# A change to a kernel

A Trainium2 kernel in raw Bass. Each change is traced through the code before it is run; then its result is given, and at the end why.

## The inputs

The reference program's inputs, by name, type and shape:

~~~text
L0_attn_x: float32 [4, 512, 128]
L0_attn_Wq: float32 [128, 128]
L0_attn_bq: float32 [128]
L0_attn_Wk: float32 [128, 128]
L0_attn_bk: float32 [128]
L0_attn_Wv: float32 [128, 128]
L0_attn_bv: float32 [128]
L0_attn_Wl: float32 [128, 128]
L0_attn_bl: float32 [128]
L0_attn_Wo: float32 [128, 128]
L0_attn_bo: float32 [128]
L0_ffn_W_r: float32 [128, 128]
L0_ffn_W_k: float32 [128, 128]
L0_ffn_W_v: float32 [128, 128]
L0_ffn_mu_r: float32 [128]
L0_ffn_mu_k: float32 [128]
~~~

## The kernel

This version passes the check below. Parts that the changes do not touch are left out, as marked.

~~~python
import concourse.bass as bass
from concourse import mybir
from contextlib import ExitStack
def sandwich_kernel(nc, x, Wq, bq, Wk, bk, Wv, bv, Wl, bl, Wo, bo, W_r, W_k, W_v, mu_r, mu_k, out):
    fp32 = mybir.dt.float32
    bf16 = mybir.dt.bfloat16
    u32 = mybir.dt.uint32
    ALU = mybir.AluOpType
    ACT = mybir.ActivationFunctionType
    AX = mybir.AxisListType
    ds = bass.ds
    NB, T, E = x.shape
    H = 16
    D = E // H
    P = 128
    NT = T // P
    GH = 4
    NG = H // GH
    BLK = NG * NT
    LEAD = 6
    PARTS = 3
    ROWS = PARTS * PARTS * D
    KEXP = ROWS + PARTS
    PAD = 64
    QUAD = 32
    SCALE = float(D) ** -0.5
# ... lines 27 to 29 left out
    with ctx:
        def sb(name, shape, dt=fp32):
            return ctx.enter_context(nc.sbuf_tensor(name, shape, dt))
        def pb(name, shape, dt=fp32):
            return ctx.enter_context(nc.psum_tensor(name, shape, dt))
        def sem(name):
            return ctx.enter_context(nc.semaphore(name))
        q_scr = nc.dram_tensor("q_scr", [NB, PARTS, D, H, T], bf16, kind="Internal").ap()
        k_scr = nc.dram_tensor("k_scr", [NB, D, PARTS, H, T], bf16, kind="Internal").ap()
# ... lines 39 to 42 left out
        w_T = sb("w_T", [P, 5, E])
        T_WK, T_WV, T_WR, T_WKF, T_WVF = range(5)
# ... lines 45 to 54 left out
        one = sb("one", [P, 1])
# ... lines 56 to 58 left out
        warm = sb("warm", [P, T], bf16)
# ... lines 60 to 65 left out
        xhT = sb("xhT", [P, 2, T])
        qf = sb("qf", [P, T])
        qr = sb("qr", [P, T])
        qp = sb("qp", [P, 2, PARTS, T], bf16)
        kf = sb("kf", [P, T])
        kr = sb("kr", [P, T])
        kp = sb("kp", [P, 2, PARTS, T], bf16)
        v_st = sb("v_st", [P, NB, NT * H * D])
        QS = [sb(f"QS{g}", [P, GH, T], bf16) for g in range(NG)]
        KS = [sb(f"KS{g}", [P, GH, T], bf16) for g in range(NG)]
        Vg = sb("Vg", [P, NG, NT, GH, QUAD])
        mx = sb("mx", [P, 2, GH * NT])
        mr = sb("mr", [P, 2, GH * NT])
        MC = GH * NT
        mm = sb("mm", [P, P], bf16)
        mmT = sb("mmT", [PARTS * MC, P], bf16)
        pT = sb("pT", [P, 2, GH, T])
        o_sb = sb("o_sb", [P, T])
        rsum = sb("rsum", [P, NT, GH])
        oq = sb("oq", [P, NT, H, D])
        oT = sb("oT", [P, T])
# ... lines 87 to 99 left out
        nm_1 = sb("nm_1", [P, NT])
        nb_1 = sb("nb_1", [P, NT])
        x1h = sb("x1h", [P, NT, E])
        xs = sb("xs", [P, 1 + T])
        dx = sb("dx", [P, T])
        xr = sb("xr", [P, T])
        xk = sb("xk", [P, T])
# ... lines 107 to 113 stand in the diff
        ve_f = sb("ve_f", [P, NT])
        rs_f = sb("rs_f", [P, NT])
        nm_f = sb("nm_f", [P, NT])
        nb_f = sb("nb_f", [P, NT])
        zf = sb("zf", [P, NT, E])
        out_sb = sb("out_sb", [P, NT, E])
# ... lines 120 to 123 left out
        psA = pb("psA", [P, 2, 2, T])
        psB = pb("psB", [P, 2, T])
        psO = pb("psO", [P, T])
        psM = pb("psM", [P, T])
        psM_b = psM[:, :].bitcast(bf16)
# ... lines 129 to 136 left out
        s_wtc = sem("s_wtc")
# ... lines 138 to 159 left out
        k_tak = sem("k_tak")
        k_r1 = sem("k_r1")
        k_p1 = sem("k_p1")
        k_p2 = sem("k_p2")
        v_rdy = sem("v_rdy")
        v_tak = sem("v_tak")
        q_wr = [sem(f"q_wr{b}") for b in range(NB)]
        k_wr = [sem(f"k_wr{b}") for b in range(NB)]
        ld = [sem(f"ld{g}") for g in range(NG)]
        LW = 1 + PARTS
        vg_rdy = sem("vg_rdy")
        a_rdy = sem("a_rdy")
        a_max = sem("a_max")
        m_p0 = sem("m_p0")
        m_r1 = sem("m_r1")
        m_p1 = sem("m_p1")
        m_p2 = sem("m_p2")
        m_rdy = sem("m_rdy")
# ... lines 178 to 204 left out
        x1T_tak = sem("x1T_tak")
        d_rdy = sem("d_rdy")
        xk_rdy = sem("xk_rdy")
        xr_rdy = sem("xr_rdy")
        kf_rdy = sem("kf_rdy")
        kf_tak = sem("kf_tak")
# ... lines 211 to 218 stand in the diff
        f_ve = sem("f_ve")
        f_rs = sem("f_rs")
        f_nm = sem("f_nm")
        f_nb = sem("f_nb")
        f_z = sem("f_z")
        out_rdy = sem("out_rdy")
# ... lines 225 to 239 left out
        z_1st = sem("z_1st")
        z_1ve = sem("z_1ve")
        z_1rs = sem("z_1rs")
        z_1h = sem("z_1h")
        z_xT = sem("z_xT")
        z_xs = sem("z_xs")
# ... lines 246 to 255 stand in the diff
        z_fve = sem("z_fve")
        z_frs = sem("z_frs")
        z_fc = sem("z_fc")
        z_out = sem("z_out")
        z_wr = sem("z_wr")
        z_bank = {"on": (psA[:, 0, 0, :], psA[:, 0, 1, :]), "oT": (psA[:, 1, 0, :], psA[:, 1, 1, :]),
                  "y": (psB[:, 0, :], psB[:, 1, :]), "x1T": (psM[:, :], psO[:, :])}
        z_bank.update({"r": z_bank["on"], "kf": z_bank["oT"], "f": z_bank["y"]})
        def z_cols(u):
            return slice(HALF * P * u, HALF * P * (u + 1))
        def z_tiles(u):
            return range(HALF * u, HALF * (u + 1))
        JOBS = [("F", "on-1", on_tak, NG, 0), ("M", "m1", m_tak, NG, 2), ("F", "oT", oT_tak, 1, 0),
                ("F", "y", y_tak, 1, 0), ("N", "on0", on_tak, NG, 1), ("M", "m2", m_tak, NG, 3),
                ("F", "x1T", x1T_tak, 1, 0), ("N", "on1", on_tak, NG, 2), ("M", "m3", m_tak, NG, 4),
                ("F", "r", r_tak, 1, 0), ("F", "kf", kf_tak, 1, 0), ("F", "f", f_tak, 1, 0),
                ("L", "m4", m_tak, NG, 5), ("N", "on2", on_tak, NG, 3)]
        PE_AT = {"on-1": (2, 1), "m1": (2, 4), "oT": (3, 0), "y": (3, 3), "on0": (5, 1), "m2": (6, 2),
                 "x1T": (8, 4), "on1": (9, 1), "m3": (10, 3), "r": (10, 4), "kf": (11, 3),
                 "f": (13, 0), "m4": (14, 3), "on2": (15, 0)}
        ACT_AT = {"o-1": (1, 1), "m1": (3, 0), "oT": (3, 1), "o0": (5, 0), "m2": (7, 0), "x1T": (9, 0),
                  "o1": (9, 0), "m3": (10, 1), "r": (11, 0), "kf": (12, 0), "o2": (13, 0),
# ... lines 278 to 284 stand in the diff
            have = [j for j in JOBS if not (first and j[0] == "F") and not (last and j[0] == "L")]
            at = [j[1] for j in have].index(job)
            if not at:
                return (m_tak, 1) if first else (on_tak, b * NG - 1)
            _, _, taken, a, c = have[at - 1]
            return taken, b * a + c
# ... lines 291 to 293 left out
        def score_bank(n, i, last):
            if last and n >= TAIL and i >= 2:
                return psA[:, 0, i - 2, :]
# ... lines 297 to 299 left out
        def _(sp):
            def load_x(b):
                sp.dma_start(x_all[:, b, :].rearrange("p (t c) -> p t c", t=NT),
                             x[b, :, :].rearrange("(t p) c -> p t c", p=P)).then_inc(s_xin[b], 16)
            load_x(0)
            for i, w in ((WK, Wk), (WV, Wv), (WL, Wl), (WQ, Wq)):
                sp.dma_start(w_in[:, i, :], w[:, :]).then_inc(s_w[i], 16)
            load_x(1)
            for i, v in ((V_BQ, bq), (V_BK, bk), (V_BV, bv), (V_BL, bl), (V_MR, mu_r), (V_MK, mu_k)):
                sp.dma_start(vec[:, i:i + 1], v.rearrange("(p a) -> p a", a=1)).then_inc(s_vec, 16)
            sp.dma_start(bo_row[:, :], bo.rearrange("(a n) -> a n", a=1)).then_inc(s_vec, 16)
            def write_part(b, i, scr, parts, made, written):
                sp.wait_ge(made, 2 * b + 2 if i == 0 else b + 1)
                sp.dma_start(scr.rearrange("d h n -> h d n"), parts[:, b % 2, i, :])\
                    .then_inc(written[b], 16)
            def write_q(b, i):
                write_part(b, i, q_scr[b, i, :, :, :], qp, (q_tak, q_p1, q_p2)[i], q_wr)
            def write_k(b, i):
                write_part(b, i, k_scr[b, :, i, :, :], kp, (k_tak, k_p1, k_p2)[i], k_wr)
            def write_parts(b):
# ... lines 320 to 325 stand in the diff
                             src.rearrange("a i d h n -> (a i d) (h n)").unsqueeze(1)
                             .broadcast_to([PARTS * D, PARTS, GH * T])).then_inc(ld[g], 16)
            def load_k(b, g):
                src = k_scr[ds(b, 1), :, :, GH * g:GH * (g + 1), :]
                for i in range(PARTS):
                    r = PARTS * D * i
                    sp.dma_start(KS[g][r:r + PARTS * D, :, :].rearrange("p h n -> p (h n)"),
                                 src.rearrange("a d j h n -> (a d j) (h n)")).then_inc(ld[g], 16)
            def put_maxima(n, g):
                sp.wait_ge(m_tak, n + 1)
                sp.dma_start(QS[g][ROWS:KEXP, :, :].rearrange("p h n -> p (h n)"),
                             mmT[:, :]).then_inc(m_in, 16)
            def store(b):
                sp.wait_ge(out_rdy, b + 1)
                sp.dma_start(out[ds(b, 1), :, :].rearrange("a (t p) c -> (a p) t c", p=P),
                             out_sb[:, :, :]).then_inc(out_wr, 16)
            for b in range(2, NB):
                load_x(b)
            for i in range(PARTS):
                write_k(0, i)
# ... lines 346 to 354 stand in the diff
            load_q(0, 1)
            for i in range(1, PARTS):
                write_q(1, i)
                write_k(1, i)
            for g in range(2, NG):
                load_k(0, g)
                load_q(0, g)
# ... lines 362 to 364 left out
            for b in range(1, NB):
                sp.wait_ge(q_wr[b], 16 * PARTS)
                sp.wait_ge(k_wr[b], 16 * PARTS)
            def batch(b, first, last):
                for g in range(NG):
                    if g < NG - 1 or not last:
                        put_maxima(b * NG + (g + 1), (g + 1) % NG)
                    if not last:
                        sp.wait_ge(b_rdy, b * (BLK * GH) + GH * NT * (g + 1))
                        load_q(b + 1, g)
                        load_k(b + 1, g)
# ... lines 376 to 378 left out
            with sp.Fori(1, NB - 1) as i:
                batch(i, False, False)
            batch(NB - 1, False, True)
            for u in range(2):
                sp.wait_ge(z_out, u + 1)
                sp.dma_start(out[NB - 1, z_cols(u), :].rearrange("(t p) c -> p t c", p=P),
                             out_sb[:, HALF * u:HALF * (u + 1), :]).then_inc(z_wr, 16)
            sp.wait_ge(out_wr, 16 * (NB - 1))
            sp.wait_ge(z_wr, 16 * 2)
        @block.gpsimd
        def _(pool):
# ... lines 390 to 398 left out
            for dst, value in ((neghalf, -0.5), (eps, EPS), (one, 1.0), (minus, -1.0)):
                last = nc.gpsimd.memset(dst[:, :], value)
            link(last)
            def copy(dst, src, free):
                return nc.gpsimd.tensor_tensor(dst, src, one[:, :].broadcast_to([P, free]), ALU.mult)
            def rstd_x(b):
                pool.wait_ge(x_st, (b + 1) * (2 * NT))
                nc.gpsimd.tensor_tensor(ve_x[:, b, :], mv_x[:, b, :, 1], eps[:, :],
                                        ALU.add).then_inc(x_ve, 1)
                pool.wait_ge(x_ve, b + 1)
                nc.gpsimd.tensor_tensor(rs_x[:, b, :], ve_x[:, b, :], neghalf[:, :],
                                        ALU.pow).then_inc(x_rs, 1)
            def scale_and_shift(b, stats, mv, ve, rs, nm, nb, v_sem, r_sem, m_sem, b_sem):
                pool.wait_ge(stats, (b + 1) * (2 * NT))
                nc.gpsimd.tensor_tensor(ve[:, :], mv[:, :, 1], eps[:, :], ALU.add).then_inc(v_sem, 1)
                nc.gpsimd.tensor_tensor(nm[:, :], mv[:, :, 0], minus[:, :], ALU.mult).then_inc(m_sem, 1)
# ... lines 415 to 418 left out
                nc.gpsimd.tensor_tensor(nb[:, :], nm[:, :], rs[:, :], ALU.mult).then_inc(b_sem, 1)
# ... lines 420 to 430 left out
            def v_group(b, g, first):
# ... lines 432 to 434 left out
                nc.gpsimd.tensor_tensor(Vg[:, g, :, :, 0:D], v[:, :, GH * g:GH * (g + 1), :],
                                        one[:, :].unsqueeze(2).unsqueeze(3).broadcast_to([P, NT, GH, D]),
                                        ALU.mult).then_inc(vg_rdy, 1)
            def split_maxima(n, g):
# ... lines 439 to 442 left out
                copy(mm[:, 0:MC], m, MC).then_inc(m_p0, 1)
# ... lines 444 to 446 left out
                copy(mm[:, MC:2 * MC], r, MC).then_inc(m_p1, 1)
# ... lines 448 to 450 left out
            def pad(g):
                nc.gpsimd.memset(KS[g][PAD:KEXP, :, :].rearrange("p h n -> p (h n)").bitcast(u32),
# ... lines 453 to 455 left out
            rstd_x(0)
            pool.wait_ge(x_rs, 1)
            for g in range(NG):
                pad(g)
            link(nc.gpsimd.memset(ones_row[:, :], 1.0))
            rstd_x(1)
            pool.wait_ge(x_rs, 2)
            link(nc.gpsimd.memset(mm[:, :], 0.0))
# ... lines 464 to 471 stand in the diff
            split_qk(2)
            split_maxima(0, 0)
            split_qk(3)
            def batch(b, first, last):
                if not first:
                    v_group(b, NG - 1, False)
# ... lines 478 to 486 left out
                if not first:
                    scale_and_shift(b - 1, x1_st, mv_1, ve_1, rs_1, nm_1, nb_1, x1_ve, x1_rs, x1_nm,
                                    x1_nb)
                    normalise_rows(b - 1, x1, x1h, rs_1, nb_1, x1_nb, x1_h, None)
                    subtract_previous(b - 1)
                if not last:
# ... lines 493 to 499 stand in the diff
                    split_maxima(b * NG + 4, 0)
                if not first:
                    finish(b - 1)
            def normalise_rows(e, src, dst, rs, nb, shifts, done, before):
                pool.wait_ge(shifts, e + 1)
                if before is not None and later(e):
                    pool.wait_ge(before, e)
                nc.gpsimd.tensor_tensor(idle_p[:, :], one[:, :], one[:, :], ALU.mult)
                for t in range(NT):
                    last = nc.gpsimd.tensor_scalar(dst[:, t, :], src[:, t, :], rs[:, t:t + 1],
                                                   nb[:, t:t + 1], ALU.mult, ALU.add)
                last.then_inc(done, 1)
            def add_x(e):
                pool.wait_ge(y_z, e + 1)
                nc.gpsimd.tensor_tensor(x1[:, :, :].rearrange("p t c -> p (t c)"),
                                        x_all[:, ds(e, 1), :].rearrange("p a n -> p (a n)"),
                                        zy[:, :, :].rearrange("p t c -> p (t c)"),
                                        ALU.add).then_inc(x1_rdy, 1)
            def subtract_previous(e):
# ... lines 519 to 528 stand in the diff
                                        ALU.mult).then_inc(ka_rdy, 1)
            def finish(e):
                scale_and_shift(e, f_st, mv_f, ve_f, rs_f, nm_f, nb_f, f_ve, f_rs, f_nm, f_nb)
                normalise_rows(e, f_sb, zf, rs_f, nb_f, f_nb, f_z, out_rdy)
                pool.wait_ge(f_z, e + 1)
                if later(e):
                    pool.wait_ge(out_wr, e * 16)
                nc.gpsimd.tensor_tensor(out_sb[:, :, :], x1[:, :, :], zf[:, :, :],
                                        ALU.add).then_inc(out_rdy, 1)
# ... lines 538 to 541 left out
            def z_rstd(u, stats, mv, ve, rs, v_sem, r_sem):
                h = slice(HALF * u, HALF * (u + 1))
                pool.wait_ge(stats, 2 * HALF * (u + 1))
                nc.gpsimd.tensor_tensor(ve[:, h], mv[:, h, 1], eps[:, h], ALU.add).then_inc(v_sem, 1)
# ... lines 546 to 551 left out
            for u in range(2):
                pool.wait_ge(z_relu, u + 1)
                nc.gpsimd.tensor_tensor(kact[:, z_cols(u)], krelu[:, z_cols(u)], krelu[:, z_cols(u)],
                                        ALU.mult).then_inc(z_ka, 1)
# ... lines 556 to 558 left out
        def _(act):
# ... lines 560 to 562 left out
            nc.scalar.copy(w_T[:, 0:2, :].rearrange("p a n -> p (a n)"), psA[:, 0, 0, 0:2 * E])\
                .then_inc(s_wtc, 1)
            def scale_x(t):
                act.wait_ge(x_c, t // 2 + 1)
                act.wait_ge(x_rs, 1)
                nc.scalar.activation(xh[:, 0, t, :], xh[:, 0, t, :], ACT.Identity,
                                     scale=rs_x[:, 0, t:t + 1]).then_inc(x_ha, 1)
# ... lines 570 to 572 left out
            nc.scalar.copy(w_kl[:, :, :].rearrange("p a n -> p (a n)"), psA[:, 1, 0, 0:2 * E])\
                .then_inc(s_wklc, 1)
            def take_xT(b):
# ... lines 576 to 578 left out
                nc.scalar.copy(xhT[:, b % 2, :], psB[:, 0, :]).then_inc(xT_tak, 1)
            def take_parts(b, ps, full, parts, bias, ready, r1, taken, written):
# ... lines 581 to 583 left out
                if b >= 2:
                    act.wait_ge(written[b - 2], 16 * PARTS)
                nc.scalar.activation(full[:, :], ps[:, :], ACT.Identity, bias=bias).then_inc(taken, 1)
                nc.scalar.activation(parts[:, b % 2, 0, :], ps[:, :], ACT.Identity,
                                     bias=bias).then_inc(taken, 1)
            def take_q(b):
                take_parts(b, psO, qf, qp, vec[:, V_BQ:V_BQ + 1], q_rdy, q_r1, q_tak, q_wr)
            def take_k(b):
                take_parts(b, psM, kf, kp, b_kl[:, 0:1], k_rdy, k_r1, k_tak, k_wr)
            def second_part(b, rest, parts, r1, p1):
                act.wait_ge(r1, b + 1)
                nc.scalar.copy(parts[:, b % 2, 1, :], rest[:, :]).then_inc(p1, 1)
            def take_v(b):
                act.wait_ge(v_rdy, b + 1)
                nc.scalar.copy(v_st[:, b, :], psB[:, 1, :]).then_inc(v_tak, 1)
            def take_first_part(ps, parts, bias, ready, taken):
                act.wait_ge(ready, 1)
                nc.scalar.activation(parts[:, 0, 0, :], ps[:, :], ACT.Identity,
                                     bias=bias).then_inc(taken, 2)
            take_xT(0)
            act.wait_ge(s_bklc, 2)
            take_first_part(psM, kp, b_kl[:, 0:1], k_rdy, k_tak)
            take_first_part(psO, qp, vec[:, V_BQ:V_BQ + 1], q_rdy, q_tak)
            second_part(0, kr, kp, k_r1, k_p1)
            second_part(0, qr, qp, q_r1, q_p1)
            take_v(0)
# ... lines 610 to 616 stand in the diff
                    act.wait_ge(m_in, n * 16)
                nc.scalar.copy(mmT[:, :], bank[0:PARTS * MC, 0:P]).then_inc(m_tak, 1)
            take_xT(1)
            act.wait_ge(s_bo, 1)
            for t in range(NT):
                last = nc.scalar.copy(bout[:, t, :], psA[:, 1, 1, 0:E])
            last.then_inc(s_boc, 1)
            def take_first_maxima(_):
                take_maxima(0, psB[:, 0, :].bitcast(bf16))
            def second_q(b):
                second_part(b, qr, qp, q_r1, q_p1)
            def second_k(b):
# ... lines 629 to 636 stand in the diff
                if later(n):
                    act.wait_ge(on_rdy, n)
                nc.scalar.copy(o_sb[:, :], psO[:, :]).then_inc(o_tak, 1)
            def take_oT(e):
                act.wait_ge(oT_rdy, e + 1)
                nc.scalar.copy(oT[:, :], psM[:, :]).then_inc(oT_tak, 1)
            def take_x1T(e):
                act.wait_ge(x1T_rdy, e + 1)
                nc.scalar.copy(xs[:, 1:1 + T], psM[:, :]).then_inc(x1T_tak, 1)
            def take_kf(e):
                act.wait_ge(kf_rdy, e + 1)
# ... lines 648 to 654 stand in the diff
                    act.wait_ge(pv_done, b * BLK + (n - 1))
                nc.scalar.activation(pT[:, n % 2, i, :], score_bank(n, i, last), ACT.Exp,
                                     scale=SCALE).then_inc(e_rdy, 1)
            def batch(b, first, last):
                for n in range(BLK):
                    take_results(b, n, 0, first, last)
# ... lines 661 to 665 left out
            def take_results(b, n, half, first, last):
                here = [name for name in ACT_AT if ACT_AT[name] == (n, half)]
                for g in range(-1, NG - 1):
                    if f"o{g}" in here and not (g < 0 and first):
                        take_o(b * NG + g)
                for g in range(1, NG + 1):
                    if f"m{g}" in here and not (g == NG and last):
# ... lines 673 to 675 left out
                if "oT" in here:
                    take_oT(b - 1)
                if "x1T" in here:
                    take_x1T(b - 1)
                if "r" in here:
                    take_r(b - 1)
                if "kf" in here:
# ... lines 683 to 687 left out
            for u in range(2):
                act.wait_ge(z_oT, u + 1)
                nc.scalar.copy(oT[:, z_cols(u)], z_bank["oT"][u][:, z_cols(u)]).then_inc(z_oTc, 1)
            def z_take_x1T(u):
                act.wait_ge(z_xT, u + 1)
                nc.scalar.copy(xs[:, 1 + HALF * P * u:1 + HALF * P * (u + 1)],
# ... lines 694 to 705 stand in the diff
                                     ACT.Relu).then_inc(z_relu, 1)
# ... lines 707 to 716 stand in the diff
                for t in z_tiles(u):
                    last = nc.scalar.activation(zf[:, t, :], f_sb[:, t, :], ACT.Identity, scale=-1.0,
                                                bias=mv_f[:, t, 0:1])
                last.then_inc(z_fc, 1)
        @block.vector
        def _(dve):
# ... lines 723 to 734 left out
            def x_normalise(b):
                dve.wait_ge(x_rs, b + 1)
                for t in range(NT):
                    last = nc.vector.tensor_scalar(xh[:, b, t, :], x_all[:, b, E * t:E * (t + 1)],
                                                   mv_x[:, b, t, 0:1], rs_x[:, b, t:t + 1],
                                                   ALU.subtract, ALU.mult)
                last.then_inc(x_h, 1)
            def first_rest(ps, bias, rest, parts, taken, r1):
                dve.wait_ge(taken, 2)
                nc.vector.scalar_tensor_tensor(out=rest[:, :], in0=ps[:, :], scalar=bias,
                                               in1=parts[:, 0, 0, :], op0=ALU.add,
# ... lines 746 to 757 left out
            for t in (0, 2):
                nc.vector.tensor_scalar(xh[:, 0, t, :], x_all[:, 0, E * t:E * (t + 1)],
                                        mv_x[:, 0, t, 0:1], rs_x[:, 0, t:t + 1],
                                        ALU.subtract, ALU.mult).then_inc(x_h0, 1)
# ... lines 762 to 764 left out
            nc.vector.tensor_tensor(b_kl[:, 0:1], psA[:, 1, 1, 0:1], vec[:, V_BL:V_BL + 1],
                                    ALU.add).then_inc(s_bklc, 1)
            nc.vector.tensor_tensor(b_kl[:, 1:2], psA[:, 1, 1, 1:2], vec[:, V_BL:V_BL + 1],
                                    ALU.add).then_inc(s_bklc, 1)
            dve.wait_ge(s_bklc, 2)
            first_rest(psM, b_kl[:, 0:1], kr, kp, k_tak, k_r1)
            first_rest(psO, vec[:, V_BQ:V_BQ + 1], qr, qp, q_tak, q_r1)
            third_part(kr, kp, k_p1, k_p2)
            third_part(qr, qp, q_p1, q_p2)
            x_normalise(1)
            nc.vector.tensor_copy(bvl_wide[:, :], b_kl[:, 1:2].broadcast_to([P, P])).then_inc(s_wide, 1)
# ... lines 776 to 781 stand in the diff
                    dve.wait_ge(m_p2, group - 1)
                c = NT * h + 2 * u
                nc.vector.tensor_reduce(out=mx[:, g % 2, c:c + 2], in_=psA[:, u, :, :],
                                        axis=AX.X, op=ALU.max).then_inc(a_max, 1)
            def normalise(n, g, oq_read):
                dve.wait_ge(on_rdy, n + 1)
                o = psM[:, :].rearrange("p (t h c) -> p t h c", t=NT, h=GH)
                nc.vector.reciprocal(rsum[:, :, :], o[:, :, :, D]).then_inc(o_rec, 1)
                dve.wait_ge(o_rec, n + 1)
                if oq_read is not None:
                    dve.wait_ge(oT_rdy, oq_read)
                nc.vector.tensor_tensor(oq[:, :, GH * g:GH * (g + 1), :], o[:, :, :, 0:D],
                                        rsum[:, :, :].unsqueeze(3).broadcast_to([P, NT, GH, D]),
                                        ALU.mult).then_inc(on_tak, 1)
# ... lines 796 to 803 stand in the diff
                                        bout[:, :, :].rearrange("p t c -> p (t c)"),
                                        ALU.add).then_inc(y_tak, 1)
                dve.wait_ge(y_tak, e + 1)
            def y_stats(e, first):
                src, to = (lambda t: ysb[:, t, :]), (y_st, e)
                if first:
# ... lines 810 to 816 left out
                    tile_stats(src, st_1, to, range(HALF))
                else:
                    stats(src, st_1, mv_1, to, range(HALF, NT))
            def mix(e, dst, mu, s):
                dve.wait_ge(d_rdy, e + 1)
                nc.vector.scalar_tensor_tensor(out=dst[:, :], in0=dx[:, :], scalar=vec[:, mu:mu + 1],
# ... lines 823 to 831 stand in the diff
                if first:
# ... lines 833 to 842 stand in the diff
                    g, h = ahead // GH % NG, ahead % GH
                    for u in range(2):
                        if ahead < BLK or not last:
                            maxima(b * NG + ahead // GH, b * BLK + ahead, g, h, u,
                                   u == 0 and (ahead >= 2 * GH or not first))
                        after_maxima(b, n, u, first)
                    if last and n == BLK - LEAD:
                        last_weights()
            def last_weights():
                for i, (mu, w) in enumerate(((V_MR, T_WR), (V_MK, T_WKF))):
                    nc.vector.tensor_scalar(w_mix[:, 2 * i, :], w_T[:, w, :], vec[:, mu:mu + 1], None,
                                            ALU.mult).then_inc(z_w, 1)
                nc.vector.tensor_scalar(w_mix[:, 4, :], w_T[:, T_WVF, :], -1.0, None,
                                        ALU.mult).then_inc(z_w, 1)
# ... lines 857 to 860 left out
                for i, w in enumerate((T_WR, T_WKF)):
                    nc.vector.tensor_tensor(w_mix[:, 2 * i + 1, :], w_T[:, w, :], w_mix[:, 2 * i, :],
# ... lines 863 to 870 left out
            def after_maxima(b, n, u, first):
                here = [name for name in DVE_AT if DVE_AT[name] == (n, u)]
                for g in range(-1, NG - 1):
                    if f"on{g}" in here and not (g < 0 and first):
# ... lines 875 to 878 left out
                if "y" in here:
                    take_y(e)
                for half in range(2):
                    if f"y_stats{half}" in here:
                        y_stats(e, half == 0)
                    if f"x1_stats{half}" in here:
                        x1_stats(e, half == 0)
                if "xr" in here:
# ... lines 887 to 895 stand in the diff
                    if f"f_stats{half}" in here:
                        f_stats(e, half == 0)
            batch(0, True, False)
            with dve.Fori(1, NB - 1) as i:
                batch(i, False, False)
            batch(NB - 1, False, True)
            e = NB - 1
            def z_normalise(u):
                dve.wait_ge(z_on, u + 1)
                h = slice(HALF * u, HALF * (u + 1))
                o = z_bank["on"][u][:, z_cols(u)].rearrange("p (t h c) -> p t h c", t=HALF, h=GH)
                nc.vector.reciprocal(rsum[:, h, :], o[:, :, :, D]).then_inc(z_rec, 1)
                dve.wait_ge(z_rec, u + 1)
                nc.vector.tensor_tensor(oq[:, h, GH * (NG - 1):H, :], o[:, :, :, 0:D],
                                        rsum[:, h, :].unsqueeze(3).broadcast_to([P, HALF, GH, D]),
                                        ALU.mult).then_inc(z_oq, 1)
# ... lines 912 to 917 left out
            def z_y(u):
                return lambda t: z_bank["y"][u][:, E * t:E * (t + 1)]
            def z_take_y(u):
                dve.wait_ge(z_yp, u + 1)
                z_stats(u, z_y(u), st_y, mv_y, z_yst)
            def z_scale_add(u, src, rs, other, dst, scales, done):
                dve.wait_ge(scales, u + 1)
                for t in z_tiles(u):
                    last = nc.vector.scalar_tensor_tensor(out=dst[:, t, :], in0=src(t),
                                                          scalar=rs[:, t:t + 1], in1=other(t),
                                                          op0=ALU.mult, op1=ALU.add)
                last.then_inc(done, 1)
            def z_take_x1(u):
# ... lines 931 to 933 left out
            def z_write(u):
                dve.wait_ge(z_fc, u + 1)
                z_scale_add(u, lambda t: zf[:, t, :], rs_f, lambda t: x1[:, t, :], out_sb, z_frs, z_out)
            def z_normalise_x1(u):
                dve.wait_ge(z_1rs, u + 1)
                for t in z_tiles(u):
# ... lines 940 to 955 stand in the diff
            for u in range(2):
# ... lines 957 to 963 stand in the diff
            z_take_f(1)
            dve.wait_ge(out_wr, 16 * (NB - 1))
            z_write(0)
            z_write(1)
        @block.tensor
        def _(pe):
            def keep_warm(count, bank=psA[:, 1, 0, :]):
# ... lines 971 to 975 left out
            for j, i in ((T_WK, WK), (T_WV, WV), (T_WR, WR), (T_WKF, WKF), (T_WVF, WVF)):
                pe.wait_ge(s_w[i], 16)
                bank, c = (0, j) if j < 2 else (1, j - 2)
                nc.tensor.transpose(psA[:, 0, bank, E * c:E * (c + 1)], w_in[:, i, :],
                                    ident[:, :]).then_inc(s_wt, 1)
            def product_by_tile(lhs, rhs, ready):
                for t in range(NT):
                    last = nc.tensor.matmul(psM[:, E * t:E * (t + 1)], lhs[:, P * t:P * (t + 1)], rhs,
                                            start=True, stop=True)
                last.then_inc(ready, 1)
            def transposes(src, ready):
                for t in range(NT):
                    last = nc.tensor.transpose(psM[:, P * t:P * (t + 1)], src(t), ident[:, :])
# ... lines 989 to 1005 left out
            def job_k(e):
# ... lines 1007 to 1011 left out
                nc.tensor.matmul(psM[:, :], w_kl[:, 0, :], xhT[:, e % 2, :], start=True, stop=True)\
# ... lines 1013 to 1035 left out
            def job_kf(e):
                pe.wait_ge(xk_rdy, e + 1)
                nc.tensor.matmul(psM[:, :], w_T[:, T_WKF, :], xk[:, :], start=True, stop=True)\
                    .then_inc(kf_rdy, 1)
            def job_r(e):
                pe.wait_ge(xr_rdy, e + 1)
                product_by_tile(xr, w_T[:, T_WR, :], r_rdy)
# ... lines 1043 to 1051 stand in the diff
                score = nc.tensor.matmul(psA[:, u, j, :], QS[g][0:ROWS, h, P * t:P * (t + 1)],
                                         KS[g][0:ROWS, h, :], start=True, stop=True)
                if j == 1:
                    score.then_inc(a_rdy, 1)
            def scores_for_exponentials(b, n, i, later_tile, last):
                g, t = n // NT, n % NT
                if t == 0 and i == 0:
# ... lines 1059 to 1062 left out
                elif last and (n > TAIL or n == TAIL and i >= 2):
                    pe.wait_ge(e_rdy, b * (BLK * GH) + (n * GH + i - 3))
                elif later_tile:
                    pe.wait_ge(e_rdy, b * (BLK * GH) + (n * GH + i - 1))
                nc.tensor.matmul(score_bank(n, i, last), KS[g][0:KEXP, i, P * t:P * (t + 1)],
                                 QS[g][0:KEXP, i, :], start=True, stop=True).then_inc(b_rdy, 1)
            def times_v(b, n, later_group):
# ... lines 1070 to 1074 left out
                pe.wait_ge(e_rdy, b * (BLK * GH) + GH * (n + 1))
                for i in range(GH):
# ... lines 1077 to 1079 left out
            pe.wait_ge(s_wtc, 1)
            pe.wait_ge(s_w[WL], 16)
            for j in range(2):
                nc.tensor.matmul(psA[:, 1, 0, E * j:E * (j + 1)], w_T[:, T_WK + j, :], w_in[:, WL, :],
# ... lines 1084 to 1087 left out
            for j in range(2):
                nc.tensor.matmul(psA[:, 1, 1, j:j + 1], w_in[:, WL, :], vec[:, V_BK + j:V_BK + j + 1],
# ... lines 1090 to 1100 left out
            nc.tensor.matmul(psA[:, 1, 1, 0:E], bvl_wide[:, :], w_in[:, WO, :], start=True, stop=False)
            nc.tensor.matmul(psA[:, 1, 1, 0:E], ones_row[:, :], bo_row[:, :], start=False,
                             stop=True).then_inc(s_bo, 1)
            job_q(1)
            job_k(1)
            job_v(1)
            keep_warm(4)
            pe.wait_ge(s_wtc, 3)
            LEAD_JOBS = {(0, 0): (("xT", 2),),
                         (1, 0): (("q", 2),),
# ... lines 1111 to 1117 stand in the diff
                    if a == 0 and u == 1:
                        pe.wait_ge(s_boc, 1)
                    if a == GH and u == 1:
# ... lines 1121 to 1127 stand in the diff
            pe.wait_ge(m_tak, 1)
            def batch(b, first, last):
                def jobs(n, place):
                    for kind, name, _, _, _ in JOBS:
                        if PE_AT[name] == (n, place) and not (first and kind == "F") \
                                and not (last and kind == "L"):
                            pe.wait_ge(*job_before(b, name, first, last))
                            run_job(name)
                def run_job(name):
                    if name.startswith("on"):
                        job_on(b * NG + int(name[2:]))
                    elif name.startswith("m"):
# ... lines 1140 to 1143 left out
                for n in range(BLK):
                    ahead = n + LEAD
                    def for_maxima(u, j):
                        if ahead < BLK or not last:
                            scores_for_maxima(b + ahead // BLK, b * BLK + ahead, ahead // GH % NG,
                                              ahead % GH, u, j)
# ... lines 1150 to 1180 left out
            def z_transposes(u, bank, src, ready):
                for t in z_tiles(u):
                    last = nc.tensor.transpose(z_bank[bank][u][:, P * t:P * (t + 1)], src(t), ident[:, :])
                last.then_inc(ready, 1)
            def z_product_by_tile(u, bank, *terms, ready):
                for t in z_tiles(u):
                    for i, (lhs, rhs) in enumerate(terms):
                        last = nc.tensor.matmul(z_bank[bank][u][:, E * t:E * (t + 1)], lhs(t), rhs,
# ... lines 1189 to 1194 left out
            def z_bias_y(u):
                nc.tensor.matmul(z_bank["y"][u][:, z_cols(u)], ones_row[:, :],
                                 w_cen[0:1, 1, :].unsqueeze(1).broadcast_to([1, HALF, E]),
                                 start=True, stop=False)
            def z_product_y(u):
                for t in z_tiles(u):
                    last = nc.tensor.matmul(z_bank["y"][u][:, E * t:E * (t + 1)],
# ... lines 1202 to 1219 left out
            def z_product_k(u):
                for i in range(2):
                    c = HALF * P * u + (1 - i)
                    last = nc.tensor.matmul(z_bank["kf"][u][:, z_cols(u)], w_mix[:, 2 + i, :],
# ... lines 1224 to 1255 left out
~~~

## The check

Each version is built for the chip and then run in the instruction-level simulator with its race detector on. The run must end, and the outputs must be finite and agree with the reference within bounds. A version can fail by a data race, a semaphore race, a deadlock, NaN or inf, wrong values, a read of memory that it has not written, or a refusal by the build. The simulator fills memory that was never written with NaN and refuses most reads of bytes that still belong to an earlier tile. The race detector takes semaphore waits and drains, with what follows from them, as order. Queue order serves between TensorE's matmuls and transposes, except in the row-tile case below; on another engine it does not order a compute instruction's write after an earlier compute instruction's read, whatever the distance. It also counts as data races, when nothing orders them, two engines on one PSUM bank and 32-partition quadrant, reads included; two matmuls from different row tiles of one tiling mode into one bank and quadrant; and two Pool instructions in which different Q7 cores both read or both write the same 16 partitions, the cores being counted from each operand's start partition. A wait on an engine's compute instruction covers its earlier compute instructions. Most reads of SBUF or PSUM bytes last written under another tensor's name are refused, padding included.

## Change 1, to the kernel above

~~~diff
--- before.py
+++ after.py
@@ -107,7 +107,6 @@
         krelu = sb("krelu", [P, T])
         kact = sb("kact", [P, T])
         er = sb("er", [P, NT * E])
-        rr = sb("rr", [P, NT * E])
         f_sb = sb("f_sb", [P, NT, E])
         st_f = sb("st_f", [P, NT, 6])
         mv_f = sb("mv_f", [P, NT, 2])
@@ -211,8 +210,6 @@
         ka_rdy = sem("ka_rdy")
         r_rdy = sem("r_rdy")
         r_tak = sem("r_tak")
-        r_add = sem("r_add")
-        r_rec = sem("r_rec")
         f_rdy = sem("f_rdy")
         f_tak = sem("f_tak")
         f_st = sem("f_st")
@@ -246,10 +243,8 @@
         z_r = sem("z_r")
         z_kf = sem("z_kf")
         z_er = sem("z_er")
-        z_add = sem("z_add")
         z_relu = sem("z_relu")
         z_ka = sem("z_ka")
-        z_gate = sem("z_gate")
         z_fp = sem("z_fp")
         z_f = sem("z_f")
         z_fst = sem("z_fst")
@@ -278,7 +273,7 @@
                   "m4": (15, 0)}
         DVE_AT = {"on-1": (2, 0), "y": (3, 1), "y_stats0": (3, 1), "y_stats1": (3, 1), "on0": (5, 1),
                   "x1_stats0": (6, 1), "x1_stats1": (6, 1), "xr": (9, 1), "on1": (9, 1), "xk": (10, 1),
-                  "gate0": (11, 0), "gate1": (11, 0), "gate2": (11, 1), "gate3": (12, 1), "f": (13, 1),
+                  "f": (13, 1),
                   "f_stats0": (13, 1), "on2": (15, 0), "f_stats1": (15, 1)}
         JOBS.sort(key=lambda j: PE_AT[j[1]])
         def job_before(b, job, first, last):
@@ -320,6 +315,18 @@
                 for i in range(PARTS):
                     write_q(b, i)
                     write_k(b, i)
+            def load_heads(b, g, h):
+                for i in range(PARTS):
+                    r = PARTS * D * i
+                    sp.dma_start(KS[g][r:r + PARTS * D, h:h + 2, :].rearrange("p h n -> p (h n)"),
+                                 k_scr[b, :, :, GH * g + h:GH * g + h + 2, :]
+                                 .rearrange("d j h n -> (d j) (h n)")).then_inc(ld[g], 16)
+                if h == 0:
+                    sp.wait_ge(q_wr[b], 16 * PARTS)
+                sp.dma_start(QS[g][0:ROWS, h:h + 2, :].rearrange("p h n -> p (h n)"),
+                             q_scr[b, :, :, GH * g + h:GH * g + h + 2, :]
+                             .rearrange("i d h n -> (i d) (h n)").unsqueeze(1)
+                             .broadcast_to([PARTS * D, PARTS, 2 * T])).then_inc(ld[g], 16)
             def load_q(b, g):
                 src = q_scr[ds(b, 1), :, :, GH * g:GH * (g + 1), :]
                 sp.dma_start(QS[g][0:ROWS, :, :].rearrange("p h n -> p (h n)"),
@@ -346,9 +353,8 @@
                 write_q(0, i)
             sp.wait_ge(s_pad, NG)
             sp.wait_ge(k_wr[0], 16 * PARTS)
-            load_k(0, 0)
-            sp.wait_ge(q_wr[0], 16 * PARTS)
-            load_q(0, 0)
+            load_heads(0, 0, 0)
+            load_heads(0, 0, 2)
             write_q(1, 0)
             write_k(1, 0)
             load_k(0, 1)
@@ -464,8 +470,8 @@
             link(nc.gpsimd.memset(Vg[:, :, :, :, D:D + 1], 1.0))
             link(nc.gpsimd.memset(xs[:, 0:1], 0.0))
             rstd_x(2)
+            rstd_x(3)
             split_qk(1)
-            rstd_x(3)
             pool.wait_ge(v_tak, 1)
             for g in range(NG):
                 v_group(0, g, True)
@@ -493,7 +499,6 @@
                     v_group(b + 1, 1, False)
                 split_maxima(b * NG + 3, 3)
                 if not first:
-                    add_one(b - 1)
                     square(b - 1)
                 if not last:
                     v_group(b + 1, 2, False)
@@ -519,10 +524,6 @@
                 pool.wait_ge(x1T_tak, e + 1)
                 nc.gpsimd.tensor_tensor(dx[:, :], xs[:, 1:1 + T], xs[:, 0:T],
                                         ALU.subtract).then_inc(d_rdy, 1)
-            def add_one(e):
-                pool.wait_ge(r_tak, e + 1)
-                nc.gpsimd.tensor_tensor(rr[:, :], er[:, :], one[:, :].broadcast_to([P, NT * E]),
-                                        ALU.add).then_inc(r_add, 1)
             def square(e):
                 pool.wait_ge(kf_tak, e + 1)
                 nc.gpsimd.tensor_tensor(kact[:, :], krelu[:, :], krelu[:, :],
@@ -610,7 +611,8 @@
             act.wait_ge(s_wt, 5)
             nc.scalar.copy(w_T[:, 2:4, :].rearrange("p a n -> p (a n)"), psA[:, 0, 1, 0:2 * E])\
                 .then_inc(s_wtc, 1)
-            nc.scalar.copy(w_T[:, 4, :], psA[:, 0, 1, 2 * E:3 * E]).then_inc(s_wtc, 1)
+            nc.scalar.activation(w_T[:, T_WVF, :], psA[:, 0, 1, 2 * E:3 * E], ACT.Identity,
+                                 scale=0.5).then_inc(s_wtc, 1)
             def take_maxima(n, bank=psM_b):
                 act.wait_ge(m_rdy, n + 1)
                 if later(n):
@@ -629,8 +631,8 @@
                 second_part(b, kr, kp, k_r1, k_p1)
             for take, b in ((take_q, 1), (take_k, 1), (take_v, 1), (second_q, 1), (take_xT, 2),
                             (second_k, 1), (take_q, 2), (take_k, 2), (take_v, 2), (second_q, 2),
-                            (take_xT, 3), (second_k, 2), (take_first_maxima, 0), (take_q, 3),
-                            (take_k, 3), (take_v, 3), (second_q, 3), (second_k, 3)):
+                            (take_xT, 3), (second_k, 2), (take_q, 3), (take_k, 3),
+                            (take_first_maxima, 0), (take_v, 3), (second_q, 3), (second_k, 3)):
                 take(b)
             def take_o(n):
                 act.wait_ge(pv_done, (n + 1) * NT)
@@ -648,7 +650,7 @@
                 nc.scalar.activation(krelu[:, :], psM[:, :], ACT.Relu).then_inc(kf_tak, 1)
             def take_r(e):
                 act.wait_ge(r_rdy, e + 1)
-                nc.scalar.activation(er[:, :], psM[:, :], ACT.Exp, scale=-1.0).then_inc(r_tak, 1)
+                nc.scalar.activation(er[:, :], psM[:, :], ACT.Tanh, scale=0.5).then_inc(r_tak, 1)
             def exponentials(b, n, i, last):
                 act.wait_ge(b_rdy, b * (BLK * GH) + (n * GH + i + 1))
                 if n >= 2 or later(b):
@@ -694,12 +696,8 @@
                                z_bank["x1T"][u][:, z_cols(u)]).then_inc(z_xs, 1)
             def z_take_r(u):
                 act.wait_ge(z_r, u + 1)
-                nc.scalar.activation(er[:, z_cols(u)], z_bank["r"][u][:, z_cols(u)], ACT.Exp,
-                                     scale=-1.0).then_inc(z_er, 1)
-            def z_add_one(u):
-                act.wait_ge(z_er, u + 1)
-                nc.scalar.activation(rr[:, z_cols(u)], er[:, z_cols(u)], ACT.Identity,
-                                     bias=one[:, :]).then_inc(z_add, 1)
+                nc.scalar.activation(er[:, z_cols(u)], z_bank["r"][u][:, z_cols(u)], ACT.Tanh,
+                                     scale=0.5).then_inc(z_er, 1)
             def z_take_k(u):
                 act.wait_ge(z_kf, u + 1)
                 nc.scalar.activation(krelu[:, z_cols(u)], z_bank["kf"][u][:, z_cols(u)],
@@ -707,10 +705,8 @@
             z_take_x1T(0)
             z_take_r(0)
             z_take_x1T(1)
-            z_add_one(0)
             z_take_k(0)
             z_take_r(1)
-            z_add_one(1)
             z_take_k(1)
             for u in range(2):
                 act.wait_ge(z_fst, 2 * HALF * (u + 1))
@@ -776,6 +772,7 @@
             x_stats(2)
             x_stats(3)
             x_normalise(2)
+            x_normalise(3)
             def maxima(group, a, g, h, u, free):
                 dve.wait_ge(a_rdy, a * 2 + (u + 1))
                 if h == 0 and u == 0 and free:
@@ -796,8 +793,6 @@
             for a in range(LEAD):
                 for u in range(2):
                     maxima(a // GH, a, a // GH, a % GH, u, False)
-                if a == 1:
-                    x_normalise(3)
             def take_y(e):
                 dve.wait_ge(y_rdy, e + 1)
                 nc.vector.tensor_tensor(ysb[:, :, :].rearrange("p t c -> p (t c)"), psM[:, :],
@@ -823,9 +818,10 @@
                                                in1=xs[:, 0:T], op0=ALU.mult, op1=ALU.add).then_inc(s, 1)
             def take_f(e):
                 dve.wait_ge(f_rdy, e + 1)
-                dve.wait_ge(r_rec, (e + 1) * NT)
-                nc.vector.tensor_tensor(f_sb[:, :, :].rearrange("p t c -> p (t c)"), psM[:, :],
-                                        er[:, :], ALU.mult).then_inc(f_tak, 1)
+                dve.wait_ge(r_tak, e + 1)
+                nc.vector.scalar_tensor_tensor(out=f_sb[:, :, :].rearrange("p t c -> p (t c)"),
+                                               in0=er[:, :], scalar=one[:, :], in1=psM[:, :],
+                                               op0=ALU.add, op1=ALU.mult).then_inc(f_tak, 1)
                 dve.wait_ge(f_tak, e + 1)
             def f_stats(e, first):
                 src, to = (lambda t: f_sb[:, t, :]), (f_st, e)
@@ -833,10 +829,6 @@
                     tile_stats(src, st_f, to, range(HALF))
                 else:
                     stats(src, st_f, mv_f, to, range(HALF, NT))
-            def sigmoid_part(e, t):
-                dve.wait_ge(r_add, e + 1)
-                nc.vector.reciprocal(er[:, E * t:E * (t + 1)], rr[:, E * t:E * (t + 1)])\
-                    .then_inc(r_rec, 1)
             def batch(b, first, last):
                 for n in range(BLK):
                     ahead = n + LEAD
@@ -887,9 +879,6 @@
                     mix(e, xr, V_MR, xr_rdy)
                 if "xk" in here:
                     mix(e, xk, V_MK, xk_rdy)
-                for t in range(NT):
-                    if f"gate{t}" in here:
-                        sigmoid_part(e, t)
                 if "f" in here:
                     take_f(e)
                 for half in range(2):
@@ -940,16 +929,14 @@
                     last = nc.vector.tensor_scalar(x1h[:, t, :], x1[:, t, :], mv_1[:, t, 0:1],
                                                    rs_1[:, t:t + 1], ALU.subtract, ALU.mult)
                 last.then_inc(z_1h, 1)
-            def z_take_gate(u):
-                dve.wait_ge(z_add, u + 1)
-                nc.vector.reciprocal(er[:, z_cols(u)], rr[:, z_cols(u)]).then_inc(z_gate, 1)
             def z_take_f(u):
                 dve.wait_ge(z_fp, u + 1)
-                dve.wait_ge(z_gate, u + 1)
+                dve.wait_ge(z_er, u + 1)
                 h = slice(HALF * u, HALF * (u + 1))
-                nc.vector.tensor_tensor(f_sb[:, h, :].rearrange("p t c -> p (t c)"),
-                                        z_bank["f"][u][:, z_cols(u)], er[:, z_cols(u)],
-                                        ALU.mult).then_inc(z_f, 1)
+                nc.vector.scalar_tensor_tensor(out=f_sb[:, h, :].rearrange("p t c -> p (t c)"),
+                                               in0=er[:, z_cols(u)], scalar=one[:, :],
+                                               in1=z_bank["f"][u][:, z_cols(u)],
+                                               op0=ALU.add, op1=ALU.mult).then_inc(z_f, 1)
                 dve.wait_ge(z_f, u + 1)
                 z_stats(u, lambda t: f_sb[:, t, :], st_f, mv_f, z_fst)
             dve.wait_ge(pv_done, NB * BLK)
@@ -957,7 +944,7 @@
                 nc.vector.tensor_copy(o_sb[:, z_cols(u)], psO[:, z_cols(u)]).then_inc(z_o, 1)
             z_normalise(0)
             z_normalise(1)
-            for step in (z_take_y, z_take_x1, z_normalise_x1, z_take_gate):
+            for step in (z_take_y, z_take_x1, z_normalise_x1):
                 step(0)
                 step(1)
             z_take_f(0)
@@ -1043,9 +1030,11 @@
             def job_f(e):
                 pe.wait_ge(ka_rdy, e + 1)
                 product_by_tile(kact, w_T[:, T_WVF, :], f_rdy)
-            def scores_for_maxima(e, a, g, h, u, j, free=False):
+            def scores_for_maxima(e, a, g, h, u, j, free=False, halves=False):
                 if u == 0 and j == 0 and h == 0:
-                    pe.wait_ge(ld[g], (e + 1) * (16 * LW))
+                    pe.wait_ge(ld[g], e * (16 * LW) + 16 * LW * (2 if g == 0 and not halves else 1))
+                if halves and u == 0 and j == 0 and h == 2:
+                    pe.wait_ge(ld[0], 16 * LW * 2)
                 if j == 0 and not free:
                     pe.wait_ge(a_max, a * 2 + (u - 1))
                 t = 2 * u + j
@@ -1111,7 +1100,8 @@
                          (1, 1): (("k", 2),),
                          (2, 0): (("v", 2),),
                          (2, 1): (("xT", 3),),
-                         (4, 0): (("q", 3), ("k", 3),),
+                         (3, 0): (("q", 3),),
+                         (3, 1): (("k", 3),),
                          (5, 0): (("v", 3),)}
             for a in range(LEAD):
                 for u in range(2):
@@ -1121,7 +1111,7 @@
                         pe.wait_ge(xT_tak, NB)
                         job_m(0, psB[:, 0, :].bitcast(bf16))
                     for j in range(2):
-                        scores_for_maxima(0, a, a // GH, a % GH, u, j, a == 0)
+                        scores_for_maxima(0, a, a // GH, a % GH, u, j, a == 0, a < GH)
                     for job, e in LEAD_JOBS.get((a, u), ()):
                         {"xT": job_xT, "q": job_q, "k": job_k, "v": job_v}[job](e)
             pe.wait_ge(v_tak, NB)
~~~

### Trace

**Step 1: hunks in order.**
- Drops buffer `rr`.
- Drops semaphores `r_add`, `r_rec`, `z_add`, `z_gate`.
- Drops `gate0`..`gate3` from `DVE_AT`.
- Adds `load_heads(b, g, h)`: three K DMAs and one Q DMA for two heads, each adding 16 to `ld[g]`.
- Replaces `load_k(0, 0)`, the `q_wr[0]` wait and `load_q(0, 0)` by two `load_heads` calls.
- Pool: `rstd_x(3)` before `split_qk(1)`; `add_one` and its call removed.
- ACT: `w_T[:, T_WVF, :]` scaled by 0.5; `take_q`/`take_k` of 3 before `take_first_maxima`; `take_r` writes tanh(r/2) to `er`; tail alike, `z_add_one` gone.
- DVE: `x_normalise(3)` earlier; `take_f` and `z_take_f` use `scalar_tensor_tensor` with `one`; the reciprocals are gone.
- PE: `scores_for_maxima` gets `halves` and new `ld` thresholds; `LEAD_JOBS` moves q3 and k3 to (3,0) and (3,1).

**Step 2: gate arithmetic.** The old gate was 1/(1+exp(-r)). The new one is (tanh(r/2)+1) times a product with WVF halved. Since sigmoid(r) = 0.5(1+tanh(r/2)), the values of f agree. The tail takes `w_mix[:, 4, :]` as -1.0 times the already halved `w_T[:, T_WVF, :]`, and `zf` is mean minus f, so the sign and the half both carry through. The value question closes.

**Step 3: operands of the new DVE op.** `in0=er[:, :]` is SBUF [128,512], `scalar=one[:, :]` is SBUF [128,1], and `in1=psM[:, :]` is the single PSUM tensor input. In the tail the widths are 256 on `in0` and `in1`. All start at partition 0. The form is legal by the PSUM rule of one PSUM tensor input per VectorE instruction. As for who fills `one`: Pool memsets it before `rstd_x`, and `x_normalise` waits `x_rs`, a later Pool increment, so the memset is covered before DVE reads it.

**Step 4: does any removed wait leave `er` or `f_sb` open?** `take_r(e)` writes `er`, last read by `take_f(e-1)`. It waits `r_rdy`. PE issues r only after its job chain has passed the job that follows f, which waits `f_tak`. For the last batch, `on2` at (15,0) follows f because `m4` is of kind L, so it waits `f_tak` before any tail product. `er` is ordered.

`f_sb` is read by Pool in `finish(e-1)`. Previously `r_add` carried that order. Now `f_rdy` comes from `job_f`, which waits `ka_rdy`; `square(e)` raises that on Pool after `finish(e-1)`. In the tail `z_ka` is raised by Pool after all of the batches, though the PE wait on it is in lines left out. Pool's lost wait on `r_tak` is subsumed by `square`'s wait on `kf_tak`, later on ACT: (12,0) against (11,0).

**Step 5: start-up reorder.** DVE runs `x_stats(3)` before `x_normalise(2)`, so Pool's `rstd_x(3)`, waiting for `x_st` at 4 * 2 * NT = 32, needs nothing from `split_qk(1)`. PE issues q3 at (3,0), k3 at (3,1), `job_m(0)` at (4,1), v3 at (5,0). ACT takes q3, k3, first maxima, v3. The orders match, and Pool's `split_qk(2)` still precedes `split_maxima(0, 0)`. No cycle appears in the printed lines.

**Step 6: totals on `ld[0]`.** LW = 4, so a full load used to add 64. Each `load_heads` adds 4 * 16 = 64, so batch 0 now gives group 0 a total of 128. Later batches add 64 each. For e = 1, not `halves`: 64 + 128 = 192, which matches 128 + 64. For e = 3: 192 + 128 = 320 = 128 + 3 * 64. For g = 1 to 3 the threshold is (e+1) * 64, as before. At a = 0 the wait is 64, at a = 2 it is 128; `a < GH` covers a = 0..3 only. The final counts are right, so no hang arises here.

**Step 7: shapes in `load_heads`.** K destination is 24 partitions by 1024, source (d j) = 24 by 2 * 512. Q destination is 72 by 1024; source [24, 1, 1024] broadcast to [24, 3, 1024], 72 rows of 1024. Rows 0..71 remain within `ROWS`; padding is guarded by `s_pad`. Nothing is out of bounds.

**Step 8: can the threshold 64 identify the first half?** SP issues, in order: three DMAs into `KS[0][.., 0:2, :]`, a wait on `q_wr[0]`, one into `QS[0][0:ROWS, 0:2, :]`, then at once, with no wait, three into `KS[0][.., 2:4, :]` and one into `QS[0][.., 2:4, :]`. All eight do `.then_inc(ld[g], 16)` on the same `ld[0]`. In `load_heads` the only wait is `if h == 0: sp.wait_ge(q_wr[b], 16 * PARTS)`, so the second call adds none. That wait concerns scratch writes and says nothing of the K loads in flight.

PE at a = 0, u = 0, j = 0 runs `pe.wait_ge(ld[g], e * (16 * LW) + 16 * LW * (...1))`, which is 64. The eight DMAs can bring 128, and any 64 of it meets the wait. For example, part of the count from the loads of heads 2 and 3 can make up the 64 while the Q load of heads 0 and 1 is still landing. The Trainium skill's DMA page states that completion is not FIFO per issuing engine, and warns that two DMAs in flight sharing a semaphore can fill each other's count; it asks for one semaphore per in-flight slot. SP queue order therefore does not close it.

Does another wait on PE order the first half? Before the lead loop PE waits on weight and input-side semaphores such as `s_wtc`; the printed ones are not raised after these loads. SP itself waits `ld[0]` nowhere in the printed lines. Nothing separates the halves.

**Step 9: contrast with the other shared counters.** Before the change the batch-0 wait on `ld[0]` needed all four DMAs (64 of 64), and the next load of group 0 is issued only behind `b_rdy`, which follows that wait. `q_wr`, `k_wr` and `s_xin` have one semaphore per batch. With `halves`, the wait at 64 is the first that asks for a part of unordered DMA increments. The second, 128 at a = 2, needs all eight and is sound.

**Step 10: weighing.** The gate rewrite holds by `ka_rdy` and `r_tak`; the reorder holds. The wait on `ld[0]` at 64 can be met by different increments on every run, whatever the data. The same place also leaves the matmul's reads of `QS[0]` and `KS[0]` unordered with first-half DMA writes, a data race of the same origin, but the semaphore fault is met at the wait itself, before those reads. The forecast is a report of a semaphore race on `ld[0]`, with a data race as the less likely label.

Verdict before the run: it fails with a semaphore race (chance of passing: 9 in 100).

### Result

The version failed with a semaphore race.

~~~text
SemaphoreRace: PE (I-2399) waits for semaphore $155 ld0 >= 64, which can be met by SP (I-81) (incremented it to 16), SP (I-82) (incremented it to 32), SP (I-83) (incremented it to 48), SP (I-85) (incremented it to 64) and also by SP (I-86) (incremented it to 80), SP (I-87) (incremented it to 96), SP (I-88) (incremented it to 112), SP (I-89) (incremented it to 128): on hardware the wait may pass after either.
~~~

## Trying a fix

Step 8 already found this fault. PE (I-2399) waits `ld0` >= 64 for heads 0 and 1; SP I-81, I-82, I-83 and I-85 are that half, and I-86 to I-89 are heads 2 and 3 on the same semaphore. A repair must count the halves apart, and correct every threshold.

~~~diff
--- before.py
+++ after.py
@@ -167,4 +167,5 @@
         ld = [sem(f"ld{g}") for g in range(NG)]
         LW = 1 + PARTS
+        ld_first = sem("ld_first")
         vg_rdy = sem("vg_rdy")
         a_rdy = sem("a_rdy")
@@ -317,9 +318,10 @@
                     write_k(b, i)
             def load_heads(b, g, h):
+                landed = ld_first if h == 0 else ld[g]
                 for i in range(PARTS):
                     r = PARTS * D * i
                     sp.dma_start(KS[g][r:r + PARTS * D, h:h + 2, :].rearrange("p h n -> p (h n)"),
                                  k_scr[b, :, :, GH * g + h:GH * g + h + 2, :]
-                                 .rearrange("d j h n -> (d j) (h n)")).then_inc(ld[g], 16)
+                                 .rearrange("d j h n -> (d j) (h n)")).then_inc(landed, 16)
                 if h == 0:
                     sp.wait_ge(q_wr[b], 16 * PARTS)
@@ -327,5 +329,5 @@
                              q_scr[b, :, :, GH * g + h:GH * g + h + 2, :]
                              .rearrange("i d h n -> (i d) (h n)").unsqueeze(1)
-                             .broadcast_to([PARTS * D, PARTS, 2 * T])).then_inc(ld[g], 16)
+                             .broadcast_to([PARTS * D, PARTS, 2 * T])).then_inc(landed, 16)
             def load_q(b, g):
                 src = q_scr[ds(b, 1), :, :, GH * g:GH * (g + 1), :]
@@ -1033,7 +1035,7 @@
             def scores_for_maxima(e, a, g, h, u, j, free=False, halves=False):
                 if u == 0 and j == 0 and h == 0:
-                    pe.wait_ge(ld[g], e * (16 * LW) + 16 * LW * (2 if g == 0 and not halves else 1))
+                    pe.wait_ge(ld_first if halves else ld[g], (e + 1) * (16 * LW))
                 if halves and u == 0 and j == 0 and h == 2:
-                    pe.wait_ge(ld[0], 16 * LW * 2)
+                    pe.wait_ge(ld[0], 16 * LW)
                 if j == 0 and not free:
                     pe.wait_ge(a_max, a * 2 + (u - 1))
~~~

`ld_first` receives exactly 64, all needed at a = 0. `ld[0]` receives 64 from heads 2 and 3, all needed at a = 2, then 64 per batch, so (e + 1) * 64 fits every later load. Those loads follow `b_rdy`, which comes after both waits. One semaphore is added where four were removed. The remaining risk is a fault hidden by the early stop, in the start-up reorder or the tail, whose waits are partly left out. Chance of passing: 82 in 100.

The patched version passed the check.

The pass confirms that `ld_first` and `ld[0]` each fill their wait of 64 with one half; the patched version was not run on a chip. The patch cures the fault, and both halves can still be in flight together. "A repair must count the halves apart" is too strong: an SP wait for `ld[0]` at 64 between the two calls would also order them, without that overlap. Of "every threshold", those of groups 1 to 3 were already right. The printed lines show no other place to mend.

## Why change 1 failed

The rule that decides is in the message, and the Trainium skill's DMA page agrees: DMAs in flight on one semaphore can fill each other's count, so a part of their total does not identify which have landed.

In the passing kernel the wait for 64 needed all four loads of the group, and the next batch's loads stood behind `b_rdy`. A chip could be harmed: PE could read `QS[0]` or `KS[0]` before their bytes land (not run on a chip).

The trace in hindsight. Step 8 decided it, and the totals in step 6 hold. Step 4 on the tail's `z_ka` wait and step 8 on PE's earlier waits rested partly on left-out lines. The patched version passes with the gate rewrite and the start-up reorder in it, so together they satisfy the check; no run tested either alone. The data race named in step 10 was not reported. It has the same origin, and the patched version lacks it, since `ld_first` now orders those reads.

To carry over. When a load is split so that the consumer may start on the first part, check whether the partial threshold can be filled by increments of the second part still in flight. If nothing orders DMAs on one semaphore, a part of their total does not identify which have landed.
